# A change to a kernel

A Trainium2 kernel in raw Bass. Each change is traced through the code before it is run; then its result is given, and at the end why.

## The inputs

From the reference program:

~~~python
kernel_name = 'mk_xattn_ffn_d4_seqx_r8_e5c9c8'
~~~

The reference program's inputs, by name, type and shape:

~~~text
x: float32 [8, 128, 256]
ctx_1024: float32 [8, 128, 128]
fside_BxSx2_0: float32 [8, 128, 2]
mask_BxS2_bf1: bool [8, 128]
L0_xattn_Wq: float32 [256, 256]
L0_xattn_Wkv: float32 [128, 512]
L0_xattn_Wout: float32 [256, 256]
L0_xattn_bout: float32 [256]
L0_ffn_w_router: float32 [256, 16]
L0_ffn_we1: float32 [16, 256, 128]
L0_ffn_we3: float32 [16, 256, 128]
L0_ffn_we2: float32 [16, 128, 256]
L0_ffn_ws1: float32 [256, 512]
L0_ffn_ws3: float32 [256, 512]
L0_ffn_ws2: float32 [512, 256]
L1_xattn_Wq: float32 [256, 2048]
L1_xattn_Wk: float32 [128, 1024]
L1_xattn_Wv: float32 [128, 1024]
L1_xattn_Wo: float32 [2048, 256]
L1_ffn_gate_w: float32 [1024, 256]
L1_ffn_up_w: float32 [1024, 256]
L1_ffn_down_w: float32 [256, 1024]
L2_xattn_Wq: float32 [256, 256]
L2_xattn_Wkv: float32 [128, 512]
L2_xattn_Wout: float32 [256, 256]
L2_xattn_bout: float32 [256]
L2_ffn_w_gate: float32 [1024, 256]
L2_ffn_w_up: float32 [1024, 256]
L2_ffn_w_down: float32 [256, 1024]
L3_xattn_Wq: float32 [256, 256]
L3_xattn_Wkv: float32 [128, 512]
L3_xattn_Wout: float32 [256, 256]
L3_xattn_bout: float32 [256]
L3_ffn_gate_w: float32 [16, 256]
L3_ffn_W1: float32 [16, 176, 256]
L3_ffn_W2: float32 [16, 256, 176]
L3_ffn_W3: float32 [16, 176, 256]
L3_ffn_Ws1: float32 [352, 256]
L3_ffn_Ws2: float32 [256, 352]
L3_ffn_Ws3: float32 [352, 256]
~~~

## The kernel

This version passes the check below. Parts that the changes do not touch are left out, as marked.

~~~python
from contextlib import ExitStack
import concourse.bass as bass
from concourse import mybir
F32 = mybir.dt.float32
F32R = mybir.dt.float32r
I32 = mybir.dt.int32
U8 = mybir.dt.uint8
ALU = mybir.AluOpType
ACT = mybir.ActivationFunctionType
AX_X = mybir.AxisListType.X
P = 128
B, S, D = 8, 128, 256
T = B * S
H = T // 2
KC = D // P
NT = H // P
# ... lines 17 to 22 left out
RW = 2304
# ... lines 24 to 36 left out
FFN_MX = [False, True, False, False]
# ... lines 38 to 44 left out
def build(nc, x_t, ctx_t, pos_rows, mask_row, mask_col, rope_w, rope_b, router_w, ffn_w0, ffn_w1,
          ffn_w2, ffn_w3, gqa_w, cols, ident_in, tri_in, out, n_phases=8):
    ffn_w = [ffn_w0, ffn_w1, ffn_w2, ffn_w3]
    PHASES = [("rope", 0), ("ffn", 0), ("gqa", 0), ("ffn", 1), ("rope", 1), ("ffn", 2), ("rope", 2),
              ("ffn", 3)][:n_phases]
    with ExitStack() as ctx:
        def sb(name, shape, dt=F32):
            return ctx.enter_context(nc.sbuf_tensor(name, shape, dt))
        def sem(name):
            return ctx.enter_context(nc.semaphore(name))
        def f32(ap):
            return ap.bitcast(F32)
        PS = ctx.enter_context(nc.psum_tensor("PS", [P, 8, 512], F32))
        cw_tab = {f: nc.dram_tensor(f"cw_tab{f}", [E, T], F32, kind="Internal").ap() for f in (0, 3)}
        turned = nc.dram_tensor("turned", [8, P, 2, H], F32, kind="Internal").ap()
        X = sb("X", [P, KC, T])
        h_hi_t = sb("h_hi_t", [P, KC, T], F32R)
        h_lo_t = sb("h_lo_t", [P, KC, T], F32R)
        h_tok = sb("h_tok", [P, 2 * NT, D])
        ctx_hi = sb("ctx_hi", [P, T], F32R)
        ctx_lo = sb("ctx_lo", [P, T], F32R)
        cos_t = sb("cos_t", [P, T])
        sin_t = sb("sin_t", [P, T])
        ident = sb("ident", [P, P])
        tri = sb("tri", [P, E, E])
        col = sb("col", [P, 28])
        turn_t = sb("turn_t", [P, 2, B, HD])
        turns = sb("turns", [P, 2, B, HD])
        pos8 = sb("pos8", [P, B, HD])
        bias_o = sb("bias_o", [P, 3, KC])
        wr_raw = sb("wr_raw", [P, 2, KC, E])
        wr_hi = sb("wr_hi", [P, 2, KC, E], F32R)
        wr_lo = sb("wr_lo", [P, 2, KC, E], F32R)
        st6 = sb("st6", [P, NT, 6])
# ... lines 79 to 84 stand in the diff
        ctx_raw = h_tok[:, 0:4, :].rearrange("p a b -> p (a b)")
        RSZ = 8 * T + 4 * 1024 + 2 * RW
        FSZ = 25984
        AR = sb("AR", [P, RSZ], F32R)
        AF = sb("AF", [P, FSZ])
        def carve(arena):
            at = [0]
# ... lines 92 to 99 left out
        rw_hi_t, rw_lo_t = r(RW), r(RW)
# ... lines 101 to 105 left out
        rw_raw = f(RW)
# ... lines 107 to 166 left out
        qw_a = f(2 * FW).rearrange("p (s n) -> p s n", s=2)
        qw_b = f(2 * FW).rearrange("p (s n) -> p s n", s=2)
        qw_s = f(2 * 3 * 32).rearrange("p (s i n) -> p s i n", s=2, i=3)
        qw = AF[:, FSZ - 8 * FW:FSZ].rearrange("p (c n) -> p c n", c=8)
        s_const, s_late, s_ctx = sem("s_const"), sem("s_late"), sem("s_ctx")
        s_x = [sem("s_x0"), sem("s_x1")]
        s_tab, s_cos = sem("s_tab"), sem("s_cos")
# ... lines 174 to 181 stand in the diff
        v_one, v_mm, v_ev = sem("v_one"), sem("v_mm"), sem("v_ev")
        rp_mm, rp_mul, rp_add, rp_hi, rp_klo, rp_qlo = (
            sem(n) for n in ("rp_mm", "rp_mul", "rp_add", "rp_hi", "rp_klo", "rp_qlo"))
        rp_wr, k_in, q_in = ([sem(f"{n}{i}") for i in range(2)] for n in ("rp_wr", "k_in", "q_in"))
        k_one, km, lg_mm, at_mx, mt_mm, mt_ok, st_mm, at_exp, at_av = (
            sem(n) for n in ("k_one", "km", "lg_mm", "at_mx", "mt_mm", "mt_ok", "st_mm", "at_exp", "at_av"))
        o_ev, o_bk, o_rc, a_ok, at_z, a_hi, a_lo, op_mm = (
            sem(n) for n in ("o_ev", "o_bk", "o_rc", "a_ok", "at_z", "a_hi", "a_lo", "op_mm"))
        w13_in, w2_in = [sem("w13_in0"), sem("w13_in1")], [sem("w2_in0"), sem("w2_in1")]
        cw_in = [sem("cw_in0"), sem("cw_in1")]
        w13_hi, w13_lo, w2_hi, w2_lo = (sem(n) for n in ("w13_hi", "w13_lo", "w2_hi", "w2_lo"))
        ab, sil, gm, g_cw, g_q, g_hi, g_lo, o_mm = (
            sem(n) for n in ("ab", "sil", "gm", "g_cw", "g_q", "g_hi", "g_lo", "o_mm"))
        r_pr, r_ev = sem("r_pr"), sem("r_ev")
        r_mm, r_sub, r_act, cw_ok, cw_turn, cw_row, cw_wr, cw_one = (
            sem(n) for n in ("r_mm", "r_sub", "r_act", "cw_ok", "cw_turn", "cw_row", "cw_wr", "cw_one"))
        q_step = sem("q_step")
        qw_ld, qw_1, qw_f, qw_2, qw_r, qw_ok = (
            [sem("qw_ld0"), sem("qw_ld1")], *(sem(n) for n in ("qw_1", "qw_f", "qw_2", "qw_r", "qw_ok")))
        qw_t = sem("qw_t")
        qg_f, qg_2, qg_r = sem("qg_f"), sem("qg_2"), sem("qg_r")
        lw_in = [sem("lw_in0"), sem("lw_in1")]
        lw_hi, lw_lo, lo_hi, lo_lo = (sem(n) for n in ("lw_hi", "lw_lo", "lo_hi", "lo_lo"))
        l_ctx, lq_mm, lq_ev, lk_mm, lk_ev, lv_mm, lv_ev = (
            sem(n) for n in ("l_ctx", "lq_mm", "lq_ev", "lk_mm", "lk_ev", "lv_mm", "lv_ev"))
        l_lg, l_add, l_max, l_sub, l_exp, l_sum, l_rcp, l_nrm, l_T, l_pT, l_av, l_ohi, l_olo, l_out = (
            sem(n) for n in ("l_lg", "l_add", "l_max", "l_sub", "l_exp", "l_sum", "l_rcp", "l_nrm", "l_T",
                             "l_pT", "l_av", "l_ohi", "l_olo", "l_out"))
        l_mk = sem("l_mk")
        s_out = sem("s_out")
# ... lines 212 to 214 left out
        def wait_x(eng, p, u):
            if p == 0:
                eng.wait_ge(s_x[u], 16)
            else:
                eng.wait_ge(x_out, 2 * (p - 1) + u + 1)
# ... lines 220 to 248 left out
        def quant_blocks(dve, step, src, ta, tb, s):
# ... lines 250 to 253 left out
            step(dve.tensor_scalar(sc, am, 1.0 / 448.0, 1e-30, ALU.mult, ALU.max))
            step(dve.reciprocal(rc, sc))
            blocks, over = scaled(ta, s[:, 2])
            step(dve.tensor_tensor(blocks, src.rearrange("p (n c) -> p n c", c=32), over, ALU.mult))
            step(dve.tensor_scalar(tb.bitcast(I32), ta.bitcast(I32), 0x7F800000, None, ALU.bitwise_and))
            return dve.tensor_scalar(tb, tb, 2.0 ** -6, FP8_ROUND, ALU.max, ALU.mult)
        def quant_front(dve, step, src, ta, tb, s):
# ... lines 261 to 265 left out
            step(dve.tensor_scalar(sc, am, 1.0 / 448.0, 1e-30, ALU.mult, ALU.max))
            step(dve.reciprocal(rc, sc))
            blocks, over = scaled(ta, s[:, 2])
            step(dve.tensor_tensor(blocks, blocks, over, ALU.mult))
            step(dve.tensor_scalar(tb.bitcast(I32), ta.bitcast(I32), 0x7F800000, None, ALU.bitwise_and))
            return dve.tensor_scalar(tb, tb, 2.0 ** -6, FP8_ROUND, ALU.max, ALU.mult)
        def quant_round(eng, step, ta, tb, s):
            step(eng.tensor_tensor(ta, ta, tb, ALU.add))
            step(eng.tensor_tensor(ta, ta, tb, ALU.subtract))
            blocks, over = scaled(ta, s[:, 1])
            return eng.tensor_tensor(blocks, blocks, over, ALU.mult)
# ... lines 277 to 283 left out
        def _(sp):
            sp.dma_start(ident[:], ident_in).then_inc(s_const, 16)
            sp.dma_start(col[:], cols).then_inc(s_const, 16)
            sp.dma_start(pos8[:], pos_rows.rearrange("b p d -> p b d")).then_inc(s_const, 16)
            sp.dma_start(ctx_raw, ctx_t).then_inc(s_ctx, 16)
            sp.dma_start(rw_raw[:, 4 * D:7 * D], rope_w[0][:, 4 * D:7 * D]).then_inc(rw_in0, 16)
            for u in range(2):
                sp.dma_start(X[:, :, half(u)], x_t.rearrange("(k p) t -> p k t", p=P)[:, :, half(u)]
                             ).then_inc(s_x[u], 16)
            sp.dma_start(rw_raw[:, 0:4 * D], rope_w[0][:, 0:4 * D]).then_inc(rw_in, 16)
            sp.dma_start(rw_raw[:, 7 * D:RW], rope_w[0][:, 7 * D:RW]).then_inc(rw_in, 16)
            sp.dma_start(bias_o[:], rope_b.rearrange("l p k -> p l k")).then_inc(s_late, 16)
# ... lines 296 to 305 stand in the diff
                    sp.dma_start(turned[t], f32(rot[:, t % 4])).then_inc(rp_wr[t % 2], 16)
                def read(t):
                    side, u, m = rot_place(t)
                    dst, arrived, parts = (K_all, k_in, (0, 0, 1)) if side == "k" else (f32(q_aug), q_in, (0, 1, 0))
                    sp.wait_ge(rp_wr[t % 2], 16 * (4 * a + t // 2 + 1))
                    for s, part in enumerate(parts):
                        sp.dma_start(dst[32 * s:32 * s + 32, GL * m:GL * m + GL, half(u)],
# ... lines 313 to 330 left out
            def ffn_loads(fi, p):
                n, cb = FFN_CHUNKS[fi], CHUNK_BASE[fi] - (8 if fi > 1 else 0)
                routed, rb = FFN_ROUTED[fi], ROUTED_BASE.get(fi)
                sp.wait_ge(x_out, 2 * p)
# ... lines 335 to 343 left out
                def cw_load(c):
# ... lines 345 to 351 left out
                    if len(spans) == 1:
                        lo, hi, e = spans[0]
                        spans = [(lo, (lo + hi) // 2, e), ((lo + hi) // 2, hi, e)]
                    if c - c0 >= 2:
                        sp.wait_ge(g_cw, 2 * (rb + c - c0) - 2)
                    for lo, hi, e in spans:
                        sp.dma_start(cw_t[lo:hi, c % 2, :],
# ... lines 359 to 364 stand in the diff
                        w_load(c, c % 2, False)
                    sp.wait_ge(cw_row, k + 1)
                    sp.dma_start(cw_tab[fi], r_lgT[0:E, :]).then_inc(cw_wr, 16)
                    sp.wait_ge(cw_wr, 16 * (k + 1))
                    for c in range(c0, 4):
                        cw_load(c)
                    for c in range(4, n):
# ... lines 372 to 380 left out
            def gqa_loads(p):
                sp.wait_ge(x_out, 2 * p)
# ... lines 383 to 395 left out
            for p, (kind, i) in enumerate(PHASES):
                if kind == "rope":
                    rope_moves(i, p)
                elif kind == "ffn" and not FFN_MX[i]:
                    ffn_loads(i, p)
                elif kind == "gqa":
                    gqa_loads(p)
            for u in range(2):
                sp.wait_ge(x_out, 2 * (len(PHASES) - 1) + u + 1)
                sp.dma_start(out.rearrange("(k p) t -> p k t", p=P)[:, :, half(u)],
                             X[:, :, half(u)]).then_inc(s_out, 16)
            sp.wait_ge(s_out, 32)
        @block.gpsimd
# ... lines 409 to 417 stand in the diff
                def add(t):
                    pool.wait_ge(rp_mul, 8 * a + t + 1)
                    pool.tensor_tensor(rot_a[t % 4], rot_a[t % 4], rot_b[t % 4],
                                       ALU.add).then_inc(rp_add, 1)
                def rest(t):
                    pool.wait_ge(rp_hi, 8 * a + t + 1)
                    pool.tensor_tensor(rot[:, t % 4, 1, :], rot_a[t % 4], f32(rot[:, t % 4, 0, :]),
                                       ALU.subtract).then_inc(rp_klo, 1)
                def masked(w):
# ... lines 427 to 432 left out
                    pool.tensor_tensor(k_msk[0:96, w % 4],
                                       K_all[0:96, GL * c + 2 * v:GL * c + 2 * v + 2, b * S:b * S + S]
                                       .unsqueeze(2).to_broadcast(shape),
                                       col[0:96, 2:6].unsqueeze(1).unsqueeze(3).to_broadcast(shape),
                                       ALU.mult).then_inc(km, 1)
# ... lines 438 to 443 left out
                add(4)
                rest(4)
                masked(UNITS * a)
                masked(UNITS * a + 1)
                add(5)
                rest(5)
                for i in range(2, UNITS):
# ... lines 451 to 459 stand in the diff
                    pool.tensor_tensor(w_lo_t[:, s, part], src, f32(w_hi_t[:, s, part]),
                                       ALU.subtract).then_inc(lo, 1)
                def route(c, s, i, u):
                    if u == 0:
                        pool.wait_ge(cw_in[s], 32 * (rb // 2 + i - WEIGHED_FROM[fi] // 2 + 1))
                    pool.wait_ge(gm, 2 * (cb + c) + u + 1)
                    pool.tensor_tensor(g_t[:, u, :], g_t[:, u, :], cw_t[:, s, half(u)],
                                       ALU.mult).then_inc(g_cw, 1)
# ... lines 468 to 475 left out
                def rounded(c, u):
                    m = 2 * c + u
                    ta, tb = q_sets[c % 2]
                    pool.wait_ge(qg_f, m + 1)
                    quant_round(pool, chain(pool, qg_2, 2 * m), ta[:, u, :], tb[:, u, :],
                                qs_by[:, 2 * (c % 2) + u]).then_inc(qg_r, 1)
                split(0, 0, slice(0, 2 * D), w13_hi, w13_lo)
# ... lines 483 to 488 stand in the diff
                        rounded(c, 0)
                        rounded(c, 1)
                    return
                if fi == 3:
                    pool.memset(cw_t[0:96, 0, :], 1.0).then_inc(cw_one, 1)
# ... lines 494 to 499 stand in the diff
                    chunk(2 * i + 1, 1, i, False, routed)
                for c in tail:
                    chunk(c, c % 2, c // 2, c == n - 1, routed)
            def gqa():
                def split(g, s, part, hi, lo):
                    pool.wait_ge(hi, g + 1)
                    pool.tensor_tensor(l_lo_t[:, s, part], l_raw[:, s, part], f32(l_hi_t[:, s, part]),
                                       ALU.subtract).then_inc(lo, 1)
# ... lines 508 to 511 left out
                def norm(g):
                    for u in range(2):
                        pool.wait_ge(l_rcp, 2 * g + u + 1)
                        v = ls_t[:, u].rearrange("p b h k -> p (b h) k")
                        pool.tensor_tensor(v, v, l_rc[:, u, :].unsqueeze(2).to_broadcast([P, 8, S]),
                                           ALU.mult).then_inc(l_nrm, 1)
# ... lines 518 to 533 left out
                head(0, 0, first=True)
                head(1, 1)
                with pool.Fori(1, 3) as i:
                    head(2 * i, 0)
                    head(2 * i + 1, 1)
                head(6, 0, qkv=False)
                head(7, 1, qkv=False, o=False)
            for p, (kind, i) in enumerate(PHASES):
# ... lines 542 to 548 stand in the diff
        def _(act):
            act.wait_ge(s_ctx, 16)
            act.activation(ctx_hi[:], ctx_raw, ACT.Copy).then_inc(s_act0, 1)
            act.wait_ge(s_ang, 7)
            act.activation(turn_t[:], turn_t[:], ACT.Sin).then_inc(s_sin, 1)
            act.wait_ge(s_sin, 1)
            act.activation(by_head[:, 0], turn_t[:, 0].unsqueeze(2).to_broadcast([P, B, P // HD, HD]),
                           ACT.Copy).then_inc(s_sin, 1)
            act.wait_ge(rw_in0, 16)
            act.activation(rw_hi_t[:, 4 * D:7 * D], rw_raw[:, 4 * D:7 * D], ACT.Copy).then_inc(rw_hi, 1)
            for x, table in enumerate((cos_t, sin_t)):
# ... lines 560 to 571 stand in the diff
                    act.activation(exp_seed[:], col[:, 6:7], ACT.Silu)
                for u in range(2):
                    n = 2 * p + u
                    act.wait_ge(ln_hT, n + 1)
                    src = PS[:, 4 + 2 * u:6 + 2 * u, :]
                    act.activation(h_hi_t[:, :, half(u)], src, ACT.Copy).then_inc(h_hi, 1)
                    if then:
                        then(u)
            def rope(a, p):
                def own_heads(n):
                    act.activation(k_msk[96:100, n], col[96:100, 8:12].unsqueeze(1).unsqueeze(3)
# ... lines 583 to 588 left out
                def root(u):
                    act.wait_ge(ln_mv, 2 * p + u + 1)
                    act.activation(sd[:, NT * u:NT * u + NT], mv[:, NT * u:NT * u + NT, 1], ACT.Sqrt,
                                   bias=col[:, 6:7]).then_inc(ln_sd, 1)
                def normed_hi(u):
                    act.wait_ge(ln_hT, 2 * p + u + 1)
                    act.activation(h_hi_t[:, :, half(u)], PS[:, 4 + 2 * u:6 + 2 * u, :], ACT.Copy).then_inc(h_hi, 1)
                root(0)
                own_heads(0)
                own_heads(1)
                if p == 0:
# ... lines 600 to 605 stand in the diff
                root(1)
                act.activation(exp_seed[:], col[:, 6:7], ACT.Exp)
# ... lines 608 to 613 stand in the diff
                rot_hi(5)
                act.wait_ge(v_mm, a + 1)
                for n in range(4):
                    act.activation(v_heads[:, 2 * n:2 * n + 2, :, 0:8].rearrange("p b h d -> p (b h) d"),
                                   PS[:, 4 + n, :].rearrange("p (h d) -> p h d", d=HD),
                                   ACT.Copy).then_inc(v_ev, 1)
                if p == 0:
# ... lines 621 to 629 left out
                def probs(w, g):
# ... lines 631 to 633 left out
                    act.activation(pT[:, w % 2, 4 * g:4 * g + 4].rearrange("p h t -> p (h t)"), PS[:, 2 + g, :],
                                   ACT.Exp, scale=HD ** -0.5).then_inc(at_exp, 1)
# ... lines 636 to 645 left out
                for i in range(UNITS + 1):
                    w, n = w0 + i, n0 + i // 2
                    if i % 2 == 0 and i >= 6:
                        attn_hi(n - 3)
                    if i >= 1:
                        max_row(w - 1)
                    if i % 2 == 1 and i >= 3:
                        o_copy(n - 1)
                    for g in range(2):
                        if i >= 1:
# ... lines 656 to 661 stand in the diff
            def next_rope_hi(p):
                if p + 1 < len(PHASES) and PHASES[p + 1][0] == "rope":
                    act.wait_ge(rw_in, 16 * (PHASES[p + 1][1] + 2))
                    act.activation(rw_hi_t, rw_raw, ACT.Copy).then_inc(rw_hi, 1)
            def ffn(fi, p):
                n, cb = FFN_CHUNKS[fi], CHUNK_BASE[fi]
                lb = cb - (8 if fi > 1 else 0)
                routed, mx = FFN_ROUTED[fi], FFN_MX[fi]
# ... lines 670 to 704 left out
                act.wait_ge(x_out, 2 * p)
                layernorm(p, mx, meanwhile=lambda: w13_split(0, 0, 0, True))
                if routed:
                    act.wait_ge(r_pr, 1 if fi == 0 else 2)
                    act.activation(r_lgT[0:E, :], PS[0:E, 0:2, :].rearrange("p a b -> p (a b)"),
                                   ACT.Copy).then_inc(r_ev, 1)
                    if fi == 0:
                        act.wait_ge(r_sub, 1)
                        act.activation(r_ex, r_lg, ACT.Exp).then_inc(r_act, 1)
                    else:
                        act.wait_ge(r_mm, 2)
# ... lines 716 to 721 stand in the diff
                        if c:
                            g_split(c - 1, 0, c == 1)
                        if c + 1 < n:
                            w13_split(c + 1, (c + 1) % 2, 0, c == 0)
# ... lines 726 to 732 stand in the diff
                w13_split(1, 1, 0, True)
                silu(0, 0)
                w2_split(0, 0, 0, True)
                silu(0, 1)
                g_split(0, 0, True)
                def chunk(c, s, i, first, last):
                    if not last:
                        w13_split(c + 1, 1 - s, i + s, False)
                    silu(c, 0)
                    g_split(c - 1, 1, first)
                    w2_split(c, s, i, first)
                    silu(c, 1)
                    g_split(c, 0, False)
                for c in range(1, peeled(fi)):
                    if routed and c == 2:
                        act.wait_ge(cw_turn, 1 if fi == 0 else 2)
# ... lines 749 to 762 stand in the diff
                def split_qk(g, s, i):
                    act.wait_ge(lw_in[s], 16 * (i + 1))
                    if g is not None:
                        act.wait_ge(lk_mm, 2 * g - 2)
                        act.wait_ge(lv_mm, g - 1)
                    act.activation(lv_w[:, s, :], l_raw[:, s, LK:LQ], ACT.Copy)
                    act.activation(l_hi_t[:, s, 0:LK], l_raw[:, s, 0:LK], ACT.Copy).then_inc(lw_hi, 1)
# ... lines 770 to 782 left out
                def head(g, s, i, first=False, qkv=True, o=True):
                    for u in range(2):
                        act.wait_ge(l_sub, 2 * g + u + 1)
                        v = ls_t[:, u].rearrange("p b h k -> p (b h k)")
                        act.activation(v, v, ACT.Exp, scale=D2 ** -0.5).then_inc(l_exp, 1)
# ... lines 788 to 812 left out
                q_copy(0, 0)
                q_copy(0, 1)
                k_copy(0)
                head(0, 0, 0, first=True)
                head(1, 1, 0)
                with act.Fori(1, 3) as i:
                    head(2 * i, 0, i)
# ... lines 820 to 825 stand in the diff
                elif kind == "ffn":
                    ffn(i, p)
                else:
                    gqa(p)
        @block.tensor
        def _(pe):
            pe.wait_ge(s_const, 3 * 16)
# ... lines 833 to 838 left out
            def ln_forward(p, halves=range(2)):
                for u in halves:
                    wait_x(pe, p, u)
                    for t in range(NT):
                        for k in range(KC):
                            tr = pe.transpose(PS[:, 4 + 2 * u + t // 2, (t % 2) * D + k * P:(t % 2) * D + k * P + P],
                                              X[:, k, u * H + t * P:u * H + t * P + P], ident[:])
                    tr.then_inc(ln_xT, 1)
# ... lines 847 to 852 stand in the diff
                                              h_tok[:, NT * u + t, k * P:k * P + P], ident[:])
                    tr.then_inc(ln_hT, 1)
            def mx_back(p):
                for u, made in enumerate((h_rd, h_q)):
                    pe.wait_ge(made, 1)
                    for t in range(NT):
                        for k in range(KC):
                            tr = pe.transpose(PS[:, 4 + 2 * u + k, t * P:t * P + P],
                                              hq_tmp[u][0][:, t * D + k * P:t * D + k * P + P], ident[:])
                    tr.then_inc(ln_hT, 1)
            def rope(a, p):
                def w(off, n):
                    return rw_hi_t[:, off:off + n], rw_lo_t[:, off:off + n]
# ... lines 866 to 886 left out
                if p == 0:
                    pe.wait_ge(s_dve0, 1)
                    pe.wait_ge(rw_lo, 1)
# ... lines 890 to 892 left out
                    ln_forward(p)
                else:
                    ln_forward(p)
                    pe.wait_ge(rw_lo, a + 2)
# ... lines 897 to 899 left out
                pe.wait_ge(rw_lo, a + 2)
# ... lines 901 to 990 left out
                        pe.wait_ge(rp_mul, 8 * (a + 1))
                pe.wait_ge(at_mx, UNITS * (a + 1))
                pe.wait_ge(a_lo, n0 + 8)
                project(0, 0)
                weigh(w0 + UNITS - 1)
                pe.wait_ge(at_exp, 2 * UNITS * (a + 1))
                project(0, 1)
# ... lines 998 to 1003 stand in the diff
                    project(1, m)
            def mx_chunks(n, cb, p):
                def w_both(v, s, k):
                    return v[:, s, 0:2 * D].rearrange("p (x k f) -> p k x f", x=2, k=KC)[:, k]
                def ab_tok(c, u):
                    s = c % 2
                    if u == 0:
# ... lines 1011 to 1046 left out
                            ab_tok(c, u)
                    for u in range(2):
                        if c >= 1:
                            g_turn(c - 1, u)
                        if c >= 2:
                            down(c - 2, u)
                for u in range(2):
# ... lines 1054 to 1060 stand in the diff
                    return
                ln_back(p)
                if FFN_ROUTED[fi]:
                    ri = 0 if fi == 0 else 1
                    if fi == 0:
                        pe.wait_ge(s_act0, 2)
                        pe.wait_ge(s_dve0, 2)
# ... lines 1068 to 1126 left out
            def gqa(p):
                ln_forward(p)
# ... lines 1129 to 1209 left out
            for p, (kind, i) in enumerate(PHASES):
                if kind == "rope":
                    rope(i, p)
                elif kind == "ffn":
                    ffn(i, p)
# ... lines 1215 to 1217 left out
        def _(dve):
# ... lines 1219 to 1229 left out
            turn_step(dve.tensor_tensor(turn_t[:, 1], pos8[:], col[:, 12:20].unsqueeze(1).to_broadcast([P, B, HD]),
                                        ALU.mult))
            turn_step(dve.tensor_scalar(turn_t[:, 0], turn_t[:, 1], 1.5707963267948966, None, ALU.add))
            turn_step(dve.tensor_scalar(turns[:], turn_t[:], TWO_PI_INV, ROUND, ALU.mult, ALU.add))
            turn_step(dve.tensor_scalar(turns[:], turns[:], ROUND, None, ALU.subtract))
            turn_step(dve.scalar_tensor_tensor(turn_t[:], turns[:], -PI_HI, turn_t[:], ALU.mult, ALU.add))
            turn_step(dve.scalar_tensor_tensor(turn_t[:], turns[:], -PI_LO, turn_t[:], ALU.mult, ALU.add))
            turn_step(dve.tensor_scalar(turn_t[:], turn_t[:], 3.1415925, -3.1415925, ALU.min, ALU.max))
            dve.wait_ge(s_sin, 1)
            turn_step(dve.tensor_tensor(
                by_head[:, 1], turn_t[:, 1].unsqueeze(2).to_broadcast([P, B, P // HD, HD]),
                col[:, 20:28].unsqueeze(1).unsqueeze(1).to_broadcast([P, B, P // HD, HD]), ALU.mult))
            dve.wait_ge(s_act0, 1)
            dve.tensor_tensor(ctx_lo[:], ctx_raw, f32(ctx_hi[:]), ALU.subtract).then_inc(s_dve0, 1)
# ... lines 1244 to 1249 stand in the diff
                    dve.tensor_tensor(h_lo_t[:, :, half(u)], PS[:, 4 + 2 * u:6 + 2 * u, :],
                                      f32(h_hi_t[:, :, half(u)]), ALU.subtract).then_inc(h_lo, 1)
                    if then:
# ... lines 1253 to 1270 stand in the diff
                                              mv[:, j, 0:1], rstd[:, j:j + 1], ALU.subtract, ALU.mult)
                    s.then_inc(ln_h, 1)
                    if mx:
                        dve.wait_ge(ln_h, n + 1)
                        quant_blocks(dve, link, h_tok[:, NT * u:NT * u + NT, :].rearrange("p t d -> p (t d)"),
                                     *hq_tmp[u], qs[:, u]).then_inc(h_fr, 1)
                if between:
                    between()
                if mx:
                    normed_lo(0)
                    dve.wait_ge(h_fr, 2)
                    quant_round(dve, link, *hq_tmp[1], qs[:, 1]).then_inc(h_q, 1)
                    normed_lo(1)
                else:
                    normed_lo(0)
                    normed_lo(1)
            def rope(a, p):
                def rot_mul(t):
                    u, bank = rot_place(t)[1], (2 * (t % 2) if t < 6 else 5)
                    dve.wait_ge(rp_mm, 8 * a + t + 1)
                    if t >= 4:
                        low, n = low_parts(t - 4)
                        dve.wait_ge(low, 4 * a + n)
                    dve.tensor_tensor(rot_a[t % 4], PS[:, bank, :], cos_t[:, half(u)], ALU.mult)
                    dve.tensor_tensor(rot_b[t % 4], PS[:, bank + 1, :], sin_t[:, half(u)],
                                      ALU.mult).then_inc(rp_mul, 1)
                def rot_rest(t):
# ... lines 1298 to 1319 stand in the diff
                                              mv[:, j, 0:1], rstd[:, j:j + 1], ALU.subtract, ALU.mult)
                    s.then_inc(ln_h, 1)
                def normed_lo(u):
                    dve.wait_ge(h_hi, 2 * p + u + 1)
                    dve.tensor_tensor(h_lo_t[:, :, half(u)], PS[:, 4 + 2 * u:6 + 2 * u, :],
                                      f32(h_hi_t[:, :, half(u)]), ALU.subtract).then_inc(h_lo, 1)
                if p == 0:
# ... lines 1327 to 1333 stand in the diff
                    dve.tensor_tensor(rw_lo_t[:, 7 * D:RW], rw_raw[:, 7 * D:RW], f32(rw_hi_t[:, 7 * D:RW]),
                                      ALU.subtract).then_inc(rw_lo, 1)
                else:
                    rot_mul(0)
                norm(0)
# ... lines 1339 to 1345 stand in the diff
                norm(1)
                rot_rest(3)
                rot_mul(4)
                normed_lo(1)
                rot_mul(5)
                if p == 0:
                    dve.wait_ge(s_act0, 2)
                    dve.tensor_tensor(wr_lo[:], wr_raw[:], f32(wr_hi[:]), ALU.subtract).then_inc(s_dve0, 1)
# ... lines 1354 to 1360 left out
                def o_norm(n):
# ... lines 1362 to 1366 left out
                    dve.tensor_tensor(a_tok[:, n % 2, :].rearrange("p (h d) -> p h d", d=8), o[:, :, 0:8],
                                      o_rcp[:, n % 2, :].unsqueeze(2).to_broadcast([P, 16, 8]),
                                      ALU.mult).then_inc(a_ok, 1)
                def attn_lo(n):
                    b, c = n % 16 // 2, n % 2
                    dve.wait_ge(a_hi, n + 1)
                    dve.tensor_tensor(h_lo_t[:, c, b * S:b * S + S], PS[:, 6, 0:P],
                                      f32(h_hi_t[:, c, b * S:b * S + S]), ALU.subtract).then_inc(a_lo, 1)
                def residual(u):
# ... lines 1376 to 1379 left out
                    s.then_inc(x_out, 1)
# ... lines 1381 to 1386 left out
                    if i % 2 == 0 and i >= 4:
                        o_norm(n0 + i // 2 - 2)
                    if i in (0, 2):
                        rot_mul(6 + i // 2)
                    if i in (4, 6):
                        rot_rest(4 + i // 2)
                residual(0)
# ... lines 1394 to 1399 stand in the diff
                gt = cmp_a[:, 0:2 * NT * e * e].rearrange("p (n i j) -> p n i j", i=e, j=e)
                link(dve.tensor_tensor(gt, vals.unsqueeze(2).to_broadcast(shape), vals.unsqueeze(3).to_broadcast(shape),
                                       ALU.is_gt))
            def largest(vals):
                for n in range(2 * NT):
                    i = dve.max(r_top[:, n, :], vals[:, n, :])
                link(i)
# ... lines 1407 to 1416 left out
            def earlier(e):
                shape = [P, 2 * NT, e, e]
                eq = cmp_b[:, 0:2 * NT * e * e].rearrange("p (n i j) -> p n i j", i=e, j=e)
                link(dve.tensor_tensor(eq, eq, tri[:, 0:e, 0:e].unsqueeze(1).to_broadcast(shape), ALU.mult))
# ... lines 1421 to 1427 left out
            def route_scores(fi):
                logits = PS[:, 2, 0:2 * NT * E].rearrange("p (n e) -> p n e", e=E)
                dve.wait_ge(r_mm, 1 if fi == 0 else 2)
                if fi == 0:
                    link(dve.tensor_reduce(r_s, logits, AX_X, ALU.max))
                    dve.tensor_tensor(r_lg, logits, r_s.unsqueeze(2).to_broadcast([P, 2 * NT, E]),
                                      ALU.subtract).then_inc(r_sub, 1)
# ... lines 1435 to 1444 left out
                link(dve.tensor_tensor(groups[1], groups[0], r_gs.unsqueeze(3).to_broadcast([P, 2 * NT, 4, 4]),
                                       ALU.mult))
                return r_m
            def route_sums():
                link(dve.scalar_tensor_tensor(r_m, r_sel, 0.0, r_ex, ALU.is_lt, ALU.mult))
                link(dve.tensor_reduce(r_s, r_m, AX_X, ALU.add))
            def route_weights(fi):
                link(dve.reciprocal(r_r, r_s))
                link(dve.tensor_scalar(r_r, r_r, TOPK / (TOPK + 1.0) if fi == 0 else 1.0, None, ALU.mult))
                dve.tensor_tensor(r_m, r_m, r_r.unsqueeze(2).to_broadcast([P, 2 * NT, E]),
                                  ALU.mult).then_inc(cw_ok, 1)
            def ffn(fi, p):
                n, cb = FFN_CHUNKS[fi], CHUNK_BASE[fi]
                routed, mx = FFN_ROUTED[fi], FFN_MX[fi]
                def gate(c, u, free):
# ... lines 1460 to 1464 left out
                    if fi == 0 and isinstance(c, int) and not weighed(fi, c):
                        dve.scalar_tensor_tensor(dst[:, u, :], sil_t[:, u, :], SHARED_SCALE[fi], PS[:, 5 + 2 * u, :],
                                                 ALU.mult, ALU.mult).then_inc(gm, 1)
                    else:
                        dve.tensor_tensor(dst[:, u, :], sil_t[:, u, :], PS[:, 5 + 2 * u, :], ALU.mult).then_inc(gm, 1)
                def gate_tok(c, u):
# ... lines 1471 to 1473 left out
                    dve.tensor_tensor(q_sets[c % 2][1][:, u, :].rearrange("p (j f) -> p j f", f=P),
                                      sil_t[:, u, :].rearrange("p (j f) -> p j f", f=P), by_token(u)[:, :, 1, :],
                                      ALU.mult).then_inc(gm, 1)
# ... lines 1477 to 1483 left out
                def w2_rest(c):
                    dve.wait_ge(w2_hi, cb + c + 1)
                    dve.tensor_tensor(w_lo_t[:, c % 2, 2 * D:FW], qw[:, c, 2 * D:FW], f32(w_hi_t[:, c % 2, 2 * D:FW]),
                                      ALU.subtract).then_inc(w2_lo, 1)
                def g_rest(c, u):
                    dve.wait_ge(g_hi, 2 * (cb + c) + u + 1)
                    dve.tensor_tensor(g_lo_t[:, u, :], PS[:, 4 + 2 * u, :] if mx else g_t[:, u, :], f32(g_hi_t[:, u, :]),
                                      ALU.subtract).then_inc(g_lo, 1)
# ... lines 1492 to 1536 left out
                for u in range(2):
# ... lines 1538 to 1540 left out
                    s.then_inc(x_out, 1)
            def gqa(p):
                layernorm(p, False)
                dve.wait_ge(l_mk, 16)
                link(dve.tensor_scalar(mbias.rearrange("p b k -> p (b k)"), mask8, MASKED, -MASKED,
                                       ALU.mult, ALU.add))
# ... lines 1547 to 1557 left out
                def v_masked(g, s):
                    dve.wait_ge(lv_mm, g + 1)
                    dve.tensor_tensor(lv_t[:, s], PS[:, 6:8, :].rearrange("p a (b d) -> p (a b) d", d=D2),
                                      mcol[:].unsqueeze(2).to_broadcast([P, B, D2]), ALU.mult).then_inc(lv_ev, 1)
                def head(g, s, i, first=False, last=False):
# ... lines 1563 to 1568 left out
                    for u in range(2):
# ... lines 1570 to 1574 left out
                        dve.tensor_tensor(v, v, l_mx[:, u, :].unsqueeze(2).to_broadcast([P, 8, S]),
                                          ALU.subtract).then_inc(l_sub, 1)
# ... lines 1577 to 1588 left out
                    for u in range(2):
                        dve.wait_ge(l_ohi, 2 * g + u + 1)
                        dve.tensor_tensor(
# ... lines 1592 to 1594 left out
                            ALU.subtract).then_inc(l_olo, 1)
# ... lines 1596 to 1604 left out
                for u in range(2):
# ... lines 1606 to 1608 left out
                    s.then_inc(x_out, 1)
            for p, (kind, i) in enumerate(PHASES):
                if kind == "rope":
                    rope(i, p)
                elif kind == "ffn":
                    ffn(i, p)
                else:
                    gqa(p)
def laid_out(i):
# ... lines 1618 to 1631 left out
    rope = []
    for l in (0, 2, 3):
        q, kv, o = n[f"L{l}_xattn_Wq"], n[f"L{l}_xattn_Wkv"], n[f"L{l}_xattn_Wout"]
        rope.append(np.concatenate([chunks(q).reshape(P, -1), chunks(q[:, swap]).reshape(P, -1), kv[:, :D],
# ... lines 1636 to 1661 left out
    return dict(
        x_t=n["x"].reshape(T, D).T, ctx_t=n["ctx_1024"].reshape(T, P).T,
        pos_rows=n["fside_BxSx2_0"][:, :, d // 4], mask_row=mask.reshape(1, T), mask_col=mask.T,
        rope_w=np.stack(rope), rope_b=np.stack([n[f"L{l}_xattn_bout"].reshape(KC, P).T for l in (0, 2, 3)]),
# ... lines 1666 to 1680 left out
~~~

## The check

Each version is built for the chip and then run in the instruction-level simulator with its race detector on. The run must end, and the outputs must be finite and agree with the reference within bounds. A version can fail by a data race, a semaphore race, a deadlock, NaN or inf, wrong values, a read of memory that it has not written, or a refusal by the build. The simulator fills memory that was never written with NaN and refuses most reads of bytes that still belong to an earlier tile.

## Change 1, to the kernel above

~~~diff
--- before.py
+++ after.py
@@ -79,6 +79,7 @@
         mv = sb("mv", [P, 2 * NT, 2])
         sd = sb("sd", [P, 2 * NT])
         rstd = sb("rstd", [P, 2 * NT])
+        shift = sb("shift", [P, 2 * NT])
         mcol8 = sb("mcol8", [P, B], U8)
         mcol = sb("mcol", [P, B])
         exp_seed = sb("exp_seed", [P, 1])
@@ -174,8 +175,8 @@
         s_act0, s_dve0 = sem("s_act0"), sem("s_dve0")
         s_sin, s_ang = sem("s_sin"), sem("s_ang")
         x_out = sem("x_out")
-        ln_xT, ln_st, ln_mv, ln_sd, ln_rs, ln_h, ln_hT = (
-            sem(n) for n in ("ln_xT", "ln_st", "ln_mv", "ln_sd", "ln_rs", "ln_h", "ln_hT"))
+        ln_xT, ln_st, ln_mv, ln_sd, ln_rs, ln_sh, ln_h, ln_h2, ln_hT = (
+            sem(n) for n in ("ln_xT", "ln_st", "ln_mv", "ln_sd", "ln_rs", "ln_sh", "ln_h", "ln_h2", "ln_hT"))
         h_fr, h_2, h_rd = sem("h_fr"), sem("h_2"), sem("h_rd")
         h_q, h_hi, h_lo = sem("h_q"), sem("h_hi"), sem("h_lo")
         rw_in, rw_in0, rw_hi, rw_lo = sem("rw_in"), sem("rw_in0"), sem("rw_hi"), sem("rw_lo")
@@ -296,10 +297,13 @@
             sp.dma_start(wr_raw[:], router_w.rearrange("l p k e -> p l k e")).then_inc(s_late, 16)
             sp.dma_start(mcol8[:], mask_col).then_inc(s_late, 16)
             sp.dma_start(tri[:], tri_in.rearrange("p (i j) -> p i j", i=E)).then_inc(s_late, 16)
+            def rope_weights(p):
+                if p < len(PHASES) and PHASES[p][0] == "rope":
+                    sp.wait_ge(x_out, 2 * (p - 1))
+                    sp.dma_start(rw_raw, rope_w[PHASES[p][1]]).then_inc(rw_in, 16)
             def rope_moves(a, p):
-                if p > 0:
-                    sp.wait_ge(x_out, 2 * (p - 1))
-                    sp.dma_start(rw_raw, rope_w[a]).then_inc(rw_in, 16)
+                if p > 0 and FFN_MX[PHASES[p - 1][1]]:
+                    rope_weights(p)
                 def write(t):
                     low, n = low_parts(t)
                     sp.wait_ge(low, 4 * a + n)
@@ -359,6 +363,7 @@
                                      cw_tab[fi][e:e + 1, :].to_broadcast([hi - lo, T])).then_inc(cw_in[c % 2], 16)
                 for c in range(2):
                     w_load(c, c, True)
+                rope_weights(p + 1)
                 if routed:
                     k, c0 = (0 if fi == 0 else 1), WEIGHED_FROM[fi]
                     for c in range(2, 4):
@@ -409,9 +414,6 @@
         def _(pool):
             def rope(a, p):
                 if a > 0:
-                    pool.wait_ge(rw_hi, a + 2)
-                    pool.tensor_tensor(rw_lo_t, rw_raw, f32(rw_hi_t), ALU.subtract).then_inc(rw_lo, 1)
-                if a > 0:
                     pool.wait_ge(x_out, 2 * p)
                 pool.memset(v9[:, B * HEADS * 9:], 0.0)
                 pool.memset(v_heads[:, :, :, 8:9], 1.0).then_inc(v_one, 1)
@@ -451,9 +453,13 @@
                     masked(UNITS * a + i)
                     if i in (3, 5):
                         add(6 + i // 5)
-            def ffn(fi):
+            def ffn(fi, p):
                 n, cb = FFN_CHUNKS[fi], CHUNK_BASE[fi]
                 routed, rb = FFN_ROUTED[fi], ROUTED_BASE.get(fi)
+                def next_rope_lo():
+                    if p + 1 < len(PHASES) and PHASES[p + 1][0] == "rope":
+                        pool.wait_ge(rw_hi, PHASES[p + 1][1] + 2)
+                        pool.tensor_tensor(rw_lo_t, rw_raw, f32(rw_hi_t), ALU.subtract).then_inc(rw_lo, 1)
                 def split(c, s, part, hi, lo):
                     pool.wait_ge(hi, cb + c + 1)
                     src = qw[:, c, part] if FFN_MX[fi] else w_raw[:, s, part]
@@ -483,6 +489,7 @@
                 if FFN_MX[fi]:
                     pool.wait_ge(h_fr, 1)
                     quant_round(pool, chain(pool, h_2), *hq_tmp[0], qs[:, 0]).then_inc(h_rd, 1)
+                    next_rope_lo()
                     for c in range(n):
                         if c + 1 < n:
                             split(c + 1, (c + 1) % 2, slice(0, 2 * D), w13_hi, w13_lo)
@@ -494,6 +501,7 @@
                     pool.wait_ge(cw_one, 1)
                 for c in range(peeled(fi)):
                     chunk(c, c % 2, c // 2, False, weighed(fi, c))
+                next_rope_lo()
                 loop_end, tail = pairs(n)
                 with pool.Fori(peeled(fi) // 2, loop_end) as i:
                     chunk(2 * i, 0, i, False, routed)
@@ -542,7 +550,7 @@
                 if kind == "rope":
                     rope(i, p)
                 elif kind == "ffn":
-                    ffn(i)
+                    ffn(i, p)
                 else:
                     gqa()
         @block.scalar
@@ -560,12 +568,20 @@
                 act.wait_ge(s_tab, x + 1)
                 act.activation(table[:], PS[:, 2 * x:2 * x + 2, :].rearrange("p a b -> p (a b)"),
                                ACT.Copy).then_inc(s_cos, 1)
+            def normed(p, u):
+                act.wait_ge(ln_sh, 2 * p + u + 1)
+                for t in range(2, NT):
+                    j = NT * u + t
+                    i = act.activation(h_tok[:, j, :], PS[:, 4 + 2 * u + t // 2, (t % 2) * D:(t % 2) * D + D],
+                                       ACT.Identity, bias=shift[:, j:j + 1], scale=rstd[:, j:j + 1])
+                i.then_inc(ln_h2, 1)
             def layernorm(p, mx, meanwhile=None, then=None):
                 for u in range(2):
                     n = 2 * p + u
                     act.wait_ge(ln_mv, n + 1)
                     act.activation(sd[:, NT * u:NT * u + NT], mv[:, NT * u:NT * u + NT, 1], ACT.Sqrt,
                                    bias=col[:, 6:7]).then_inc(ln_sd, 1)
+                    normed(p, u)
                     if u == 0 and meanwhile:
                         meanwhile()
                 if mx:
@@ -600,6 +616,7 @@
                     act.wait_ge(rw_in, 32)
                     act.activation(rw_hi_t[:, 0:4 * D], rw_raw[:, 0:4 * D], ACT.Copy)
                     act.activation(rw_hi_t[:, 7 * D:RW], rw_raw[:, 7 * D:RW], ACT.Copy).then_inc(rw_hi, 1)
+                normed(p, 0)
                 rot_hi(0)
                 normed_hi(0)
                 rot_hi(1)
@@ -608,6 +625,7 @@
                 own_heads(2)
                 own_heads(3)
                 rot_hi(2)
+                normed(p, 1)
                 rot_hi(3)
                 normed_hi(1)
                 rot_hi(4)
@@ -656,6 +674,7 @@
                             probs(w - 1, g)
                     if i in (3, 5):
                         rot_hi(6 + i // 5)
+                act.activation(exp_seed[:], col[:, 6:7], ACT.Sqrt)
                 o_copy(n0 + 15)
                 attn_hi(n0 + 14)
                 attn_hi(n0 + 15)
@@ -716,6 +735,7 @@
                         act.activation(r_ex, PS[:, 2, 0:2 * NT * E].rearrange("p (n e) -> p n e", e=E),
                                        ACT.Sigmoid).then_inc(r_act, 1)
                 if mx:
+                    next_rope_hi(p)
                     for c in range(n):
                         silu(c, 0)
                         silu(c, 1)
@@ -726,7 +746,7 @@
                         if c:
                             g_split(c - 1, 1, c == 1)
                         w2_split(c, c % 2, 0, c < 2)
-                    next_rope_hi(p)
+                    act.activation(exp_seed[:], col[:, 6:7], ACT.Sqrt)
                     g_split(n - 1, 0, False)
                     g_split(n - 1, 1, False)
                     return
@@ -749,14 +769,14 @@
                         act.activation(r_lgT[0:E, :], PS[0:E, 4:6, :].rearrange("p a b -> p (a b)"),
                                        ACT.Copy).then_inc(cw_row, 1)
                     chunk(c, c % 2, c // 2, c == 1, False)
+                next_rope_hi(p)
                 loop_end, tail = pairs(n)
                 with act.Fori(peeled(fi) // 2, loop_end) as i:
                     chunk(2 * i, 0, i, False, False)
                     chunk(2 * i + 1, 1, i, False, False)
                 for c in tail:
-                    if c == n - 1:
-                        next_rope_hi(p)
                     chunk(c, c % 2, c // 2, False, c == n - 1)
+                act.activation(exp_seed[:], col[:, 6:7], ACT.Sqrt)
                 g_split(n - 1, 1, False)
             def gqa(p):
                 act.wait_ge(x_out, 2 * p)
@@ -820,6 +840,7 @@
                     head(2 * i + 1, 1, i)
                 head(6, 0, 3, qkv=False)
                 head(7, 1, 3, qkv=False, o=False)
+                act.activation(exp_seed[:], col[:, 6:7], ACT.Sqrt)
             for p, (kind, i) in enumerate(PHASES):
                 if kind == "rope":
                     rope(i, p)
@@ -847,6 +868,7 @@
             def ln_back(p, halves=range(2)):
                 for u in halves:
                     pe.wait_ge(ln_h, 2 * p + u + 1)
+                    pe.wait_ge(ln_h2, 2 * p + u + 1)
                     for t in range(NT):
                         for k in range(KC):
                             tr = pe.transpose(PS[:, 4 + 2 * u + k, t * P:t * P + P],
@@ -998,6 +1020,7 @@
                 out_turn(n0 + 14)
                 o_back(n0 + 15)
                 out_turn(n0 + 15)
+                ln_forward(p + 1, [0])
                 pe.wait_ge(a_hi, 16 * (a + 1))
                 pe.wait_ge(a_lo, 16 * (a + 1))
                 for m in range(KC):
@@ -1054,7 +1077,7 @@
                     down(n - 1, u)
             def ffn(fi, p):
                 n, cb = FFN_CHUNKS[fi], CHUNK_BASE[fi]
-                ln_forward(p)
+                ln_forward(p, [1] if PHASES[p - 1][0] == "rope" else range(2))
                 if FFN_MX[fi]:
                     mx_back(p)
                     mx_chunks(n, cb, p)
@@ -1244,6 +1267,15 @@
             dve.wait_ge(rw_hi, 1)
             dve.tensor_tensor(rw_lo_t[:, 4 * D:7 * D], rw_raw[:, 4 * D:7 * D], f32(rw_hi_t[:, 4 * D:7 * D]),
                               ALU.subtract).then_inc(rw_lo, 1)
+            def stats(p, u):
+                dve.wait_ge(ln_xT, 2 * p + u + 1)
+                for t in range(NT):
+                    s = dve.bn_stats(st6[:, t, :], PS[:, 4 + 2 * u + t // 2, (t % 2) * D:(t % 2) * D + D])
+                s.then_inc(ln_st, 1)
+                dve.wait_ge(ln_st, 2 * p + u + 1)
+                for t in range(NT):
+                    s = dve.bn_aggr(mv[:, NT * u + t, :], st6[:, t, :])
+                s.then_inc(ln_mv, 1)
             def layernorm(p, mx, between=None, then=None):
                 def normed_lo(u):
                     dve.wait_ge(h_hi, 2 * p + u + 1)
@@ -1253,18 +1285,14 @@
                         then(u)
                 for u in range(2):
                     n = 2 * p + u
-                    dve.wait_ge(ln_xT, n + 1)
-                    for t in range(NT):
-                        s = dve.bn_stats(st6[:, t, :], PS[:, 4 + 2 * u + t // 2, (t % 2) * D:(t % 2) * D + D])
-                    s.then_inc(ln_st, 1)
-                    dve.wait_ge(ln_st, n + 1)
-                    for t in range(NT):
-                        s = dve.bn_aggr(mv[:, NT * u + t, :], st6[:, t, :])
-                    s.then_inc(ln_mv, 1)
+                    if u == 1 or p == 0 or PHASES[p - 1][0] != "rope":
+                        stats(p, u)
                     dve.wait_ge(ln_sd, n + 1)
                     dve.reciprocal(rstd[:, NT * u:NT * u + NT], sd[:, NT * u:NT * u + NT]).then_inc(ln_rs, 1)
                     dve.wait_ge(ln_rs, n + 1)
-                    for t in range(NT):
+                    dve.scalar_tensor_tensor(shift[:, NT * u + 2:NT * u + NT], mv[:, NT * u + 2:NT * u + NT, 0], -1.0,
+                                             rstd[:, NT * u + 2:NT * u + NT], ALU.mult, ALU.mult).then_inc(ln_sh, 1)
+                    for t in range(2):
                         j = NT * u + t
                         s = dve.tensor_scalar(h_tok[:, j, :],
                                               PS[:, 4 + 2 * u + t // 2, (t % 2) * D:(t % 2) * D + D],
@@ -1298,22 +1326,14 @@
                     dve.wait_ge(rp_hi, 8 * a + t + 1)
                     dve.tensor_tensor(rot[:, t % 4, 1, :], rot_a[t % 4], f32(rot[:, t % 4, 0, :]),
                                       ALU.subtract).then_inc(rp_qlo, 1)
-                def stats(u):
-                    n = 2 * p + u
-                    dve.wait_ge(ln_xT, n + 1)
-                    for t in range(NT):
-                        s = dve.bn_stats(st6[:, t, :], PS[:, 4 + 2 * u + t // 2, (t % 2) * D:(t % 2) * D + D])
-                    s.then_inc(ln_st, 1)
-                    dve.wait_ge(ln_st, n + 1)
-                    for t in range(NT):
-                        s = dve.bn_aggr(mv[:, NT * u + t, :], st6[:, t, :])
-                    s.then_inc(ln_mv, 1)
                 def norm(u):
                     n = 2 * p + u
                     dve.wait_ge(ln_sd, n + 1)
                     dve.reciprocal(rstd[:, NT * u:NT * u + NT], sd[:, NT * u:NT * u + NT]).then_inc(ln_rs, 1)
                     dve.wait_ge(ln_rs, n + 1)
-                    for t in range(NT):
+                    dve.scalar_tensor_tensor(shift[:, NT * u + 2:NT * u + NT], mv[:, NT * u + 2:NT * u + NT, 0], -1.0,
+                                             rstd[:, NT * u + 2:NT * u + NT], ALU.mult, ALU.mult).then_inc(ln_sh, 1)
+                    for t in range(2):
                         j = NT * u + t
                         s = dve.tensor_scalar(h_tok[:, j, :],
                                               PS[:, 4 + 2 * u + t // 2, (t % 2) * D:(t % 2) * D + D],
@@ -1327,7 +1347,7 @@
                     dve.wait_ge(s_cos, 2)
                     rot_mul(0)
                     rot_mul(1)
-                stats(0)
+                stats(p, 0)
                 if p == 0:
                     dve.wait_ge(rw_hi, 2)
                     dve.tensor_tensor(rw_lo_t[:, 0:4 * D], rw_raw[:, 0:4 * D], f32(rw_hi_t[:, 0:4 * D]), ALU.subtract)
@@ -1339,7 +1359,7 @@
                 if p > 0:
                     rot_mul(1)
                 normed_lo(0)
-                stats(1)
+                stats(p, 1)
                 rot_mul(2)
                 rot_mul(3)
                 rot_rest(2)
@@ -1394,6 +1414,7 @@
                 attn_lo(n0 + 14)
                 o_norm(n0 + 15)
                 attn_lo(n0 + 15)
+                stats(p + 1, 0)
                 residual(1)
             def above(vals, e):
                 shape = [P, 2 * NT, e, e]
~~~

### Trace

1. Hunks in order.
- SBUF: new tensor `shift` [P, 8].
- Semaphores: new `ln_sh` and `ln_h2`.
- SP: `rope_weights(p)` factored out, called from `rope_moves` only after an MX ffn, and from `ffn_loads` as `rope_weights(p + 1)`.
- Pool: the `rw_lo_t` subtraction leaves `rope` for `next_rope_lo()` in `ffn(fi, p)`, in the MX branch and after the peeled chunks.
- ACT: `normed(p, u)` writes `h_tok` rows t = 2, 3 from PSUM bank 5+2u, inside `layernorm` and twice in `rope`; dummy `Sqrt` activations on `exp_seed`; `next_rope_hi(p)` moved earlier.
- PE: `ln_back` also waits `ln_h2`; rope ends with `ln_forward(p + 1, [0])`; ffn then does only half 1 after a rope.
- DVE: shared `stats(p, u)`; `shift` computed with `ln_sh`; normalisation loops cut to `range(2)`; `stats(p + 1, 0)` at rope's end.

2. Weight loads. PHASES: p=0 rope0, 1 ffn0, 2 gqa, 3 ffn1 (MX), 4 rope1, 5 ffn2, 6 rope2, 7 ffn3. `rope_moves(1, 4)` sees `FFN_MX[1]` True and loads after `x_out` >= 6. `rope_moves(2, 6)` sees `FFN_MX[2]` False, but `ffn_loads(2, 5)` calls `rope_weights(6)`, waiting `x_out` >= 10. ffn0 looks at gqa and ffn3 at index 8 = len, so neither loads. p=0 is cut off by `p > 0`. `rw_in`: 32 from the start, then 48, 64; ACT waits 16*(1+2)=48 and 16*(2+2)=64. One load each, and the same thresholds as before on `x_out`.

3. Does `rw_hi`/`rw_lo` still count right? `rw_hi` is 2 after rope0; `next_rope_hi` makes 3, then 4. Pool waits `PHASES[p + 1][1] + 2` = 3 and 4. `rw_lo` is 2 after the two DVE increments, then 3, 4, against PE's `a + 2`. The previous rope's matmuls on `rw_hi_t` precede the `x_out` value that gates ACT's `layernorm`. The counts agree.

4. Can moving them deadlock? In ffn1, Pool stands at `pool.wait_ge(rw_hi, 3)` after `quant_round(...).then_inc(h_rd, 1)`. ACT reaches `next_rope_hi(3)` after its layernorm, which needs `h_rd` (already posted) and `h_q` from DVE. SP's load needs only `x_out` >= 6. In ffn2, Pool waits after its peeled chunks and ACT copies after its own; the visible ACT peeled chunks wait on no later Pool chunk. Parts of the helpers are left out; nothing printed closes a cycle.

5. New ACT operation: `ACT.Identity` with `bias=shift[:, j:j+1]`, `scale=rstd[:, j:j+1]`, input from PSUM. ScalarE computes func(scale*in+bias) and may read PSUM; per-partition pointers are allowed. With shift = (mv * -1) * rstd the result is (x - mean)*rstd, matching the DVE half. Slice `NT*u+2:NT*u+NT` with NT = 4 covers j = 2,3 and 6,7, exactly the columns `normed` reads.

6. Same-engine hazards around `shift`: `mv` was written before `ln_mv`, and `ln_sd` follows it through ACT, so the read is ordered; `rstd` is covered by `dve.wait_ge(ln_rs, n + 1)`. ACT waits `ln_sh` >= 2p+u+1. Phase 0: u=0 gives 1, u=1 gives 2; phase 3: 7 and 8; phase 7: 15 and 16. One increment per half per phase.

7. PSUM bank collision between ACT and DVE? For u=0 DVE reads t=0,1 in bank 4 and ACT reads t=2,3 in bank 5; for u=1 banks 6 and 7. Different banks. PE's overwrite by `ln_back` in banks 4+2u+k waits both `ln_h` and `ln_h2`. For the non-MX path this holds.

8. `ctx_raw` aliases `h_tok[:, 0:4, :]`, and ACT now writes rows 2,3 in phase 0. ACT's own read is earlier with `s_act0`; DVE's read by `ctx_lo` increments `s_dve0` before DVE gets to `ln_sh`, and DVE's queue is FIFO. That old read is far behind.

9. Rope order. DVE: `stats(p, 0)`, (p=0: wait `rw_hi` 2), norm(0). ACT: root(0), the weight copies, then `normed(p, 0)`: no cycle. Half 1: DVE runs stats, rot_mul(2), rot_mul(3), rot_rest(2), norm(1); ACT root(1), rot_hi(2), then `normed(p, 1)`. `rot_rest(2)` needs rot_hi(2), which stands before `normed(p, 1)`. It can proceed.

10. Rope tail. `ln_forward(p + 1, [0])` waits `x_out` >= 2p+1, posted by `residual(0)`, whose matmuls `project(0, 0)` and `project(0, 1)` were issued earlier on PE. It writes banks 4 and 5; `stats(p + 1, 0)` waits `ln_xT` >= 2(p+1)+1. The following ffn does half 1 only, and DVE's layernorm skips u=0 after a rope, so each half counts once. Which banks the last `project(1, m)` uses is left out; no printed line settles that.

11. Now every reader of `h_tok` that used to lean on `ln_h`. `ln_back` gained `ln_h2`. The other reader is in DVE's `layernorm` for mx: `dve.wait_ge(ln_h, n + 1)` then `quant_blocks(dve, link, h_tok[:, NT * u:NT * u + NT, :]...)`. It reads all four rows. At phase 3, u=0, n=6: DVE posts `ln_sh` = 7, writes rows 0,1, posts `ln_h` = 7, waits for 7, and starts reading rows 0..3. Rows 2,3 come from ACT, which posts only `ln_h2` = 7.

12. Does anything else order them? The last ACT increment DVE waited on is `ln_sd`, before `normed`. `ln_h2` is waited on by PE in `ln_back` alone, and the MX phase takes `mx_back`, which waits `h_rd` and `h_q`. The left-out first lines of `quant_blocks` are unchanged and predate `ln_h2`, and the function is handed no such semaphore. DVE's two copies and ACT's two activations run side by side after `ln_sh`; engines synchronise only through semaphores. So the read of rows 2,3 (and 6,7 for u=1) is unordered with ACT's write.

13. Weighing. Phases 0 to 2 show no fault in the printed lines. At phase 3 the missing order exists on every schedule; if ACT is late, the quantiser takes stale rows, but the detector would speak first. The unseen banks in step 10 are only a possibility, of the same class. Forecast: a data race on `h_tok` between ACT `normed` and DVE `quant_blocks` in ffn 1.

Verdict before the run: it fails with a data race (chance of passing: 4 in 100).

### Result

The version failed with a data race.

~~~text
RaceCondition: Single-core race (core 0)
READ(h_tok) without proper synchronization with prior op WRITE(h_tok) which is Activation instruction #426, but this READ is only synchronized with Activation instructions through #425.
Prior Instruction I-2213 : ACT Activation wait:S[ln_sh]>=7 out=[dt.float32@h_tok_set+512:[[2048, 128], [1, 256]]] in=[dt.float32@PS_set+2560:[[4096, 128], [1, 256]], dt.float32@shift_set+2:[[8, 128], [1, 1]], dt.float32@rstd_set+2:[[8, 128], [1, 1]], 0] func=ActivationFunctionType.Identity 
Current Instruction I-10953 : DVE TensorReduce wait:S[ln_h]>=7 out=[dt.float32@AF_set+7680:[[25984, 128], [1, 32]]] in=[dt.float32@h_tok_set:[[2048, 128], [32, 32], [1, 32]]] op=AluOpType.max axis=AxisListType.X apply_absolute_value=True  update:S[q_step]++1
~~~

## Trying a fix

Steps 11 and 12 found this. Activation #426, I-2213 after `ln_sh` >= 7, writes `h_tok+512`, which is row 2; DVE's I-10953, likely `quant_blocks`' opening reduction, waits only `ln_h` >= 7. DVE must also wait `ln_h2` >= `n + 1`, which covers both halves.

~~~diff
--- before.py
+++ after.py
@@ -1301,4 +1301,5 @@
                     if mx:
                         dve.wait_ge(ln_h, n + 1)
+                        dve.wait_ge(ln_h2, n + 1)
                         quant_blocks(dve, link, h_tok[:, NT * u:NT * u + NT, :].rearrange("p t d -> p (t d)"),
                                      *hq_tmp[u], qs[:, u]).then_inc(h_fr, 1)
~~~

`ln_h2` reaches 7 and 8 in phase 3, once per half and after row 3, so both reductions follow ACT's writes. ACT's `normed` needs only `ln_sh`, which DVE posts before this wait, so no cycle forms. PE's `mx_back` follows through `h_rd` and `h_q`. The remaining risk is a later fault, in the moved rope weights or the `ln_forward` at the tail of rope 1, though rope 0's tail raised no report. Chance of passing: 87 in 100.

The patched version passed the check.

The run confirms the race cure and shows no deadlock or second fault; the patched version was not run on a chip. The wait adds no more order than the read of four rows needs. "needs only `ln_sh`" holds for `normed` itself, but half 1 also stands behind `w13_split`, whose waits are left out. Calling I-10953 `quant_blocks`' opening was a guess at a left-out line, marked likely.

## Why change 1 failed

The deciding rule is in the Trainium skill's architecture overview: engines run in parallel and synchronise only through semaphores. VectorE's own increment meets the wait on `ln_h`, so that wait says nothing of ScalarE's rows. Before the change VectorE wrote all four rows itself under `ln_h`, which therefore covered the whole read. A chip could quantise stale rows (not run).

The trace in hindsight. Steps 11 and 12 decided it, and their reader, writer and count hold. The recount of `rw_in`, `rw_hi`, `ln_sh`, `x_out` and the printed banks agrees with the code. Step 4 rested partly on left-out helpers and step 10 on the unseen banks of `project(1, m)`. The patched version keeps both places unchanged, so the check finds neither a deadlock nor a race there; that settles nothing about the chip. Step 12 set aside the left-out opening of `quant_blocks` by inference, and the message and the passing run bear that out.

To carry over. When part of a buffer's writes moves to another engine with its own semaphore, list every reader of that buffer, including those on the engine that used to write it all, and check that each one that reads the moved part is ordered after the new writes, for instance by a wait on the new semaphore or through a chain of waits that includes one.
